# A change to a kernel

A Trainium2 kernel in raw Bass. Each change is traced through the code before it is run; then its result is given, and at the end why.

## The inputs

The reference program's inputs, by name, type and shape:

~~~text
L0_attn_h: float32 [8, 512, 256]
L0_attn_W0: float32 [256, 768]
L0_attn_W1: float32 [256, 768]
L0_ffn_centroids: float32 [8, 256]
L0_ffn_gamma: float32 [8, 256]
L0_ffn_beta: float32 [8, 256]
L0_ffn_W1: float32 [8, 1024, 256]
L0_ffn_b1: float32 [8, 1024]
L0_ffn_W2: float32 [8, 256, 1024]
L0_ffn_b2: float32 [8, 256]
L1_attn_xw: float32 [256]
L1_attn_rW: float32 [256, 256]
L1_attn_kW: float32 [256, 256]
L1_attn_vW: float32 [256, 256]
L1_attn_gW: float32 [256, 256]
L1_attn_r_la: float32 [64, 256]
L1_attn_r_lb: float32 [256, 64]
L1_attn_r_ll: float32 [256]
L1_attn_k_la: float32 [64, 256]
L1_attn_k_lb: float32 [256, 64]
L1_attn_k_ll: float32 [256]
L1_attn_v_la: float32 [64, 256]
L1_attn_v_lb: float32 [256, 64]
L1_attn_v_ll: float32 [256]
L1_attn_g_la: float32 [64, 256]
L1_attn_g_lb: float32 [256, 64]
L1_attn_g_ll: float32 [256]
L1_attn_d_la: float32 [64, 256]
L1_attn_d_lb: float32 [256, 64]
L1_attn_d_ll: float32 [256]
L1_attn_ln_w: float32 [16]
L1_attn_ln_b: float32 [16]
L1_attn_oW: float32 [256, 256]
L1_attn_init_state: float32 [16, 16, 16]
L1_attn_u: float32 [256]
L1_ffn_w_ln1: float32 [256]
L1_ffn_Wq: float32 [256, 1024]
L1_ffn_Wkva: float32 [256, 64]
L1_ffn_Wkvb: float32 [32, 512]
L1_ffn_Wo: float32 [1024, 256]
L1_ffn_w_ln2: float32 [256]
L1_ffn_Wgate: float32 [256, 8]
L1_ffn_expert_bias: float32 [8]
L1_ffn_Wg: float32 [8, 256, 128]
L1_ffn_Wu: float32 [8, 256, 128]
L1_ffn_Wd: float32 [8, 128, 256]
L1_ffn_sWg: float32 [1, 256, 128]
L1_ffn_sWu: float32 [1, 256, 128]
L1_ffn_sWd: float32 [1, 128, 256]
~~~

## The kernel

This version passes the check below. Parts that the changes do not touch are left out, as marked.

~~~python
from contextlib import ExitStack
import concourse.bass as bass
import numpy as np
from concourse import mybir
F32 = mybir.dt.float32
BF16 = mybir.dt.bfloat16
I32 = mybir.dt.int32
U32 = mybir.dt.uint32
ALU = mybir.AluOpType
ACT = mybir.ActivationFunctionType
X = mybir.AxisListType.X
P = 128
B, T, D = 8, 512, 256
NT = T // P
KD = D // P
TILES = B * NT
E, F = 8, 1024
FC = F // P
ROW = D + 1
SLOTS = TILES + E - 1
# ... lines 21 to 30 left out
for _name, _n in (("ident", P), ("before", P), ("ones", P), ("iota", E), ("slot", SLOTS),
# ... lines 32 to 42 left out
def constants():
    c = np.zeros((P, NCONST), np.float32)
    def put(name, a):
        at, n = CONST[name]
        c[:, at:at + n] = a
    p = np.arange(P)
    put("ident", np.eye(P))
    put("before", p[:, None] < p[None, :])
    put("ones", 1.0)
    put("iota", np.arange(E)[None, :])
    put("slot", np.arange(SLOTS)[None, :] * P)
    red = np.zeros((P, HD // 4, 32), np.float32)
    spread = np.zeros((P, P), np.float32)
    mean = np.zeros((P, P), np.float32)
# ... lines 57 to 70 left out
    cos, sin = np.ones((P, T), np.float32), np.zeros((P, T), np.float32)
    for base in (ND, ND + 64):
        for r in range(RD):
            cos[base + r] = np.cos(ang[:, r // 2])
            sin[base + r] = np.sin(ang[:, r // 2]) * (1.0 if r % 2 else -1.0)
    put("cos", cos)
    put("sin", sin)
    return c
class Arena:
    def __init__(self, tensor, at=0):
        self.tensor, self.at = tensor, at
    def take(self, *shape):
        n = 1
        for s in shape:
            n *= s
        view = self.tensor[:, self.at:self.at + n]
        self.at += n
        assert self.at <= self.tensor.shape[1], self.at
        if len(shape) == 2:
            return view.rearrange("p (a b) -> p a b", a=shape[0])
        if len(shape) == 3:
            return view.rearrange("p (a b c) -> p a b c", a=shape[0], b=shape[1])
        return view
class Steps:
    def __init__(self, base):
        self.base, self.n = base, 0
# ... lines 97 to 108 stand in the diff
        mv = mem.take(NT, 2)
# ... lines 110 to 127 stand in the diff
        padded, ends, starts = spare.take(E), spare.take(E), spare.take(E)
# ... lines 129 to 145 stand in the diff
        gru_sig = sem("gru_sig")
        gru_read = sem("gru_read")
        gru_step = sem("gru_step")
        gru_scan = sem("gru_scan")
        kept_h = sem("kept_h")
        h_ready = sem("h_ready")
        s_turned = sem("s_turned")
        s_out = sem("s_out")
        s_stored = sem("s_stored")
        chain = sem("chain")
        route_mm = sem("route_mm")
        route_read = sem("route_read")
        pos_done = sem("pos_done")
        alpha_done = sem("alpha_done")
# ... lines 160 to 199 stand in the diff
            def turn_in(b):
# ... lines 201 to 231 stand in the diff
                                                       h2[:, m, i * P:(i + 1) * P], ident)
                    last.then_inc(s_turned, 1)
            def ranks():
                pe.wait_ge(chain, 4)
                oh = onehot.rearrange("p t e -> p (t e)")
                for n, name in enumerate(("before", "ones")):
# ... lines 238 to 328 stand in the diff
                nc.vector.memset(var_eps, EPS)
                for i in range(NT):
                    nc.vector.bn_aggr(mv[:, i, :], stats[:, i, :]).then_inc(dve_step, 1)
                for i in range(NT):
# ... lines 333 to 380 stand in the diff
                nc.vector.tensor_reduce(top, scores, X, ALU.max).then_inc(top_done, 1)
                v.wait_ge(top_done, 1)
                nc.vector.tensor_tensor(cand, scores, top.rearrange("p (t o) -> p t o", o=1).broadcast_to([P, TILES, E]),
                                        ALU.is_ge).then_inc(chain, 1)
                v.wait_ge(chain, link.next())
                iota = const[:, CONST["iota"][0]:CONST["iota"][0] + E].rearrange("p (o e) -> p o e", o=1).broadcast_to([P, TILES, E])
                nc.vector.scalar_tensor_tensor(cand, cand, -float(E), iota, ALU.mult, ALU.add).then_inc(chain, 1)
                v.wait_ge(chain, link.next())
                nc.vector.tensor_reduce(first, cand, X, ALU.min).then_inc(chain, 1)
                v.wait_ge(chain, link.next())
                nc.vector.tensor_tensor(onehot, cand, first.rearrange("p (t o) -> p t o", o=1).broadcast_to([P, TILES, E]),
                                        ALU.is_equal).then_inc(chain, 1)
                link.next()
            def positions():
                v.wait_ge(route_mm, 1)
                rank = bank[6][:, 0:TILES * E].rearrange("p (t e) -> p t e", e=E)
                counts = bank[7][:, 0:TILES * E].rearrange("p (t e) -> p t e", e=E)
                one = const[:, CONST["ones"][0]:CONST["ones"][0] + TILES]
                for e in range(E):
                    last = nc.vector.tensor_tensor_scan(incl[:, :, e], one, counts[:, :, e], 0.0, ALU.mult, ALU.add)
                last.then_inc(chain, 1)
                v.wait_ge(chain, link.next())
                nc.vector.tensor_tensor(excl, incl, counts, ALU.subtract).then_inc(chain, 1)
                nc.vector.tensor_scalar_add(pad_i, incl[:, TILES - 1, :], float(P - 1)).then_inc(chain, 1)
                link.next()
                v.wait_ge(chain, link.next())
                nc.vector.tensor_tensor(excl, excl, rank, ALU.add).then_inc(route_read, 1)
                nc.vector.tensor_single_scalar(pad_i, pad_i, 7, ALU.arith_shift_right).then_inc(chain, 1)
                v.wait_ge(chain, link.next())
                nc.vector.tensor_scalar_mul(padded, pad_i, float(P)).then_inc(chain, 1)
                v.wait_ge(chain, link.next())
                nc.vector.tensor_tensor_scan(ends, one[:, 0:E], padded, 0.0, ALU.mult, ALU.add).then_inc(chain, 1)
                v.wait_ge(chain, link.next())
                nc.vector.tensor_tensor(starts, ends, padded, ALU.subtract).then_inc(chain, 1)
                v.wait_ge(chain, link.next())
                v.wait_ge(route_read, 1)
                nc.vector.tensor_tensor(excl, excl, starts.rearrange("p (o e) -> p o e", o=1).broadcast_to([P, TILES, E]),
                                        ALU.add).then_inc(chain, 1)
                v.wait_ge(chain, link.next())
                nc.vector.tensor_tensor(excl, excl, onehot, ALU.mult).then_inc(chain, 1)
                v.wait_ge(chain, link.next())
                nc.vector.tensor_reduce(posf, excl, X, ALU.add).then_inc(chain, 1)
                v.wait_ge(chain, link.next())
                nc.vector.memset(pos_all[:, TILES:TILES + NT], 0)
                nc.vector.tensor_copy(pos_all[:, 0:TILES], posf).then_inc(pos_done, 1)
                slot = const[:, CONST["slot"][0]:CONST["slot"][0] + SLOTS].rearrange("p (t o) -> p t o", o=1).broadcast_to([P, SLOTS, E])
                nc.vector.tensor_tensor(slot_ge, slot, ends.rearrange("p (o e) -> p o e", o=1).broadcast_to([P, SLOTS, E]),
                                        ALU.is_ge).then_inc(chain, 1)
                v.wait_ge(chain, link.next())
                nc.vector.tensor_reduce(slot_e, slot_ge, X, ALU.add).then_inc(chain, 1)
                v.wait_ge(chain, link.next())
# ... lines 432 to 455 stand in the diff
            g.wait_ge(half_set, 1)
# ... lines 457 to 494 stand in the diff
        def sem(name):
            return ctx.enter_context(nc.semaphore("b_" + name))
        xs = [mem.take(ROW) for _ in range(RING)]
        n_tok = mem.take(D)
        stats, mv = mem.take(6), mem.take(2)
        var_eps, rstd, neg_half = mem.take(1), mem.take(1), mem.take(1)
        nT = [mem.take(KD, P) for _ in range(2)]
        z_sb = mem.take(F)
        hT = mem.take(FC, P)
        f_sb = [mem.take(D) for _ in range(2)]
        g_sb = [mem.take(D) for _ in range(RING)]
        gamma, beta = mem.take(E * KD), mem.take(E * KD)
        b1 = mem.take(E * FC)
        b2 = mem.take(E * D)
        turn_bank, z_bank, zT_bank, out_bank = bank[0], bank[1:3], bank[3:5], bank[5:7]
        small_in = sem("small_in")
        xs_in = [sem(f"xs_in{u}") for u in range(RING)]
        var_done = sem("var_done")
        stat_step = sem("stat_step")
        rstd_done = sem("rstd_done")
        n_done = sem("n_done")
        n_turned = sem("n_turned")
        nT_done = sem("nT_done")
# ... lines 518 to 531 left out
        def tiles(engine, tile):
            with engine.Fori(0, ROUNDS) as j:
# ... lines 534 to 537 left out
        def expert_of(engine, k):
            return engine.value_load(tile_expert[0:1, bass.ds(k, 1)], min_val=0, max_val=E - 1)
        @block.sync
        def _(sp):
            for dst, name in ((gamma, "gammaT"), (beta, "betaT"), (b1, "b1T")):
                sp.dma_start(dst, io[name][:, :]).then_inc(small_in, 16)
            sp.dma_start(b2[0:1, :], io["b2row"][:, :]).then_inc(small_in, 16)
            for k in range(RING):
                sp.dma_start(xs[k], dram["sorted"][k * P:(k + 1) * P, :]).then_inc(xs_in[k], 16)
            for dst, src in loads:
                sp.dma_start(dst, src).then_inc(weights_in, 16)
            def store(k, u):
                sp.wait_ge(g_done, k + 1 + 2)
                sp.dma_start(dram["g"][bass.ds(k * P, P), :], g_sb[u]).then_inc(g_stored[u], 16)
            with sp.Fori(0, ROUNDS) as j:
                for u in range(RING):
                    k = RING * j + u
                    store(k, u)
                    sp.dma_start(xs[u], dram["sorted"][bass.ds((k + RING) * P, P), :]).then_inc(xs_in[u], 16)
            for u in range(REST):
                store(RING * ROUNDS + u, u)
# ... lines 559 to 562 left out
        def _(pe):
            ident = const[:, 0:P]
            ones_row = const[0:1, CONST["ones"][0]:CONST["ones"][0] + P]
            def turn_norm(k):
                pe.wait_ge(n_done, k + 1)
                if not (isinstance(k, int) and k == 0):
                    pe.wait_ge(nT_done, k)
                for c in range(KD):
                    last = nc.tensor.transpose(turn_bank[:, c * P:(c + 1) * P], n_tok[:, c * P:(c + 1) * P], ident)
                last.then_inc(n_turned, 1)
            def expand(k, u):
                e = expert_of(pe, k)
                pe.wait_ge(nT_done, k + 1)
                for half in range(2):
                    for c in range(KD):
                        last = nc.tensor.matmul(z_bank[half][:, :], nT[u % 2][:, c, :],
                                                w1s[:, bass.ds(e * (KD * F) + (c * F + half * 512), 512)],
# ... lines 580 to 598 left out
            pe.wait_ge(ffn_loaded, 16 * 2 * E)
# ... lines 600 to 612 left out
        def _(act):
            act.sem_inc(g_done, 2)
            for u in range(RING):
                act.sem_inc(g_stored[u], 16)
            def z_out(k):
                act.wait_ge(z_mm, k + 1)
                nc.scalar.activation(z_sb[:, 0:512], z_bank[0][:, :], ACT.Copy).then_inc(z_left, 1)
# ... lines 620 to 639 left out
        def _(v):
            v.sem_inc(f_done, 2)
            v.wait_ge(small_in, 64)
            def norm(k, u):
                step = Steps(2 * k)
                v.wait_ge(xs_in[u % RING], 4 * k - (4 * (u % RING) - 16))
                nc.vector.bn_stats(stats, xs[u % RING][:, 0:D]).then_inc(stat_step, 1)
                v.wait_ge(stat_step, step.next())
                nc.vector.memset(var_eps, EPS)
                nc.vector.bn_aggr(mv, stats).then_inc(stat_step, 1)
                v.wait_ge(stat_step, step.next())
                nc.vector.tensor_scalar_add(var_eps, mv[:, 1:2], EPS).then_inc(var_done, 1)
                v.wait_ge(rstd_done, k + 1)
                nc.vector.tensor_scalar(n_tok, xs[u % RING][:, 0:D], mv[:, 0:1], rstd, ALU.subtract, ALU.mult).then_inc(n_done, 1)
# ... lines 654 to 670 left out
            def finish(k, u):
                v.wait_ge(out_mm, k + 1)
                v.wait_ge(g_done, k + 1)
                nc.vector.scalar_tensor_tensor(f_sb[u % 2], out_bank[u % 2][:, 0:D], xs[u][:, D:D + 1], xs[u][:, 0:D],
                                               ALU.mult, ALU.add).then_inc(f_done, 1)
# ... lines 676 to 691 left out
        def _(g):
            g.memset(neg_half, -0.5).then_inc(n_set := sem("neg_set"), 1)
            g.wait_ge(n_set, 1)
            with g.Fori(0, SLOTS) as k:
                g.wait_ge(var_done, k + 1)
                nc.gpsimd.tensor_tensor(rstd, var_eps, neg_half, ALU.pow).then_inc(rstd_done, 1)
PAIR = {"r": (0, 0), "k": (0, 64), "v": (1, 0), "g": (1, 64), "d": (2, 0), "w": (2, 64)}
MIX_ORDER = "drkvg"
# ... lines 700 to 709 left out
COPIES = 4
# ... lines 711 to 717 left out
    steps, at = [[]], 0
# ... lines 719 to 728 left out
        self.at = {name: n for n, (name, _) in enumerate(table)}
# ... lines 730 to 732 left out
        self.order = {who: [x for x, w in table if w == who] for who in "avh"}
# ... lines 734 to 771 left out
    for dst, name in ([(w["la_w"], "laT"), (w["kva_w"], "kva2"), (w["q_w"], "L1_ffn_Wq"), (w["o_w"], "oWT"),
                       (w["gate_w"], "L1_ffn_Wgate")] + [(w["rkvg_w"][x], x + "WT") for x in "rkvg"]):
        loads.append((dst, io[name].rearrange("(k p) n -> p k n", p=P)))
    return w, loads
def phase_c(nc, io, dram, mem, const, psum, bank, pos_all, second, second_loads, weights_in, out):
    with ExitStack() as ctx:
        def sem(name):
            return ctx.enter_context(nc.semaphore("c_" + name))
# ... lines 780 to 790 left out
        at = 0
# ... lines 792 to 800 left out
        x2, xn = mem.take(NT, D), mem.take(NT, D)
# ... lines 802 to 818 left out
        stats, mv = mem.take(NT, 6), mem.take(NT, 2)
        var_eps, rstd, ssq, rms = mem.take(NT), mem.take(NT), mem.take(NT), mem.take(NT)
# ... lines 821 to 831 left out
        x_in, s_in, g_in = early.take(NT, D), early.take(NT, D), early.take(NT, D)
# ... lines 833 to 847 left out
        xn_turned, xnT_left, xnT_right = sem("xn_turned"), sem("xnT_left"), sem("xnT_right")
        x2_kept = sem("x2_kept")
        copy_in = [sem(f"copy_in{i}") for i in range(COPIES)]
# ... lines 851 to 858 left out
        xn_done, ssq_done, ms_done, rms_done, xb_done = (sem(x) for x in ("xn_done", "ssq_done", "ms_done", "rms_done", "xb_done"))
# ... lines 860 to 869 left out
        (s_mm, s_max, s_exp, s_inv, inv_wide, s_turn, s_keep, kv_done, scan_done, prod_done, red_mm, y_read, pv_mm, inv_mm, y_raw,
         y_out) = (sem(x) for x in ("score_mm", "max", "exp", "rowinv", "inv_wide", "turn", "keep", "kv", "scan", "prod",
# ... lines 872 to 881 left out
        def _(sp):
            def load(dst, src):
                sp.dma_start(dst, src).then_inc(weights_in, 16)
            sp.dma_start(x_in, io["L0_attn_h"][0].rearrange("(i p) d -> p i d", p=P)).then_inc(x_loaded, 16)
            sp.dma_start(s_in, dram["s"][0:T, :].rearrange("(i p) d -> p i d", p=P)).then_inc(x_loaded, 16)
# ... lines 887 to 890 left out
            def load_sequence(b):
                sp.dma_start(x_in, x_rows[bass.ds(b * T, T), :].rearrange("(i p) d -> p i d", p=P)).then_inc(x_loaded, 16)
                sp.dma_start(s_in, dram["s"][bass.ds(b * T, T), :].rearrange("(i p) d -> p i d", p=P)).then_inc(x_loaded, 16)
            def store_sequence(b):
                sp.wait_ge(out_ready, b + 1 + 1)
                sp.dma_start(out_rows[bass.ds(b * T, T), :].rearrange("(i p) d -> p i d", p=P), acc).then_inc(stored, 16)
# ... lines 897 to 901 left out
            def copy_value(b, n):
                m, at = n // HD, rho(0, n % HD)
                sp.wait_ge(kv_done, UNITS * b + n + 1)
                sp.dma_start(copies[n % COPIES],
                             dram["v"][m, at:at + HG, :].unsqueeze(0).broadcast_to([HD, HG, T])
                             ).then_inc(copy_in[n % COPIES], 16)
# ... lines 908 to 911 left out
            def sequence(b, last):
                for m in range(KD):
                    sp.wait_ge(a_read, pre.read(b, f"pr_v{m}"))
                    sp.dma_start(dram["v"][m], proj["v"][:, m, :]).then_inc(v_out, 16)
                for n in range(STATES - 1):
                    first_column(b, n)
                sp.wait_ge(v_out, 16 * KD * b + 16 * KD)
                first_column(b, STATES - 1)
                for n in range(UNITS):
                    copy_value(b, n)
                    if n > STATES:
                        first_column(b, n - 1)
                    if n == EARLY + COPIES and not last:
                        sp.wait_ge(pv_mm, GROUPS * b + 2 * GROUPS)
                        load_sequence(b + 1)
                first_column(b, UNITS - 1)
                store_sequence(b)
# ... lines 929 to 934 left out
        def _(pe):
            ident = const[:, 0:P]
# ... lines 937 to 942 left out
            def product(b, name, pairs, rows=slice(0, P)):
                begin(b, name, pre, pre_read)
                dst = bank[pre.bank(name)]
# ... lines 946 to 948 left out
            def turn(dst, src, name, b, table, sems, signal):
# ... lines 950 to 957 left out
            def project(b, x):
                src = mix[MIX_ORDER.index(x) % 2]
# ... lines 960 to 974 left out
            def scores(b, i):
# ... lines 976 to 1029 left out
            def turn_head(b):
                pe.wait_ge(xn_done, b + 1)
                for k, name in enumerate((last_g, last_u)):
                    for i in range(NT):
                        last = nc.tensor.transpose(bank[post.bank(name)][:, i * P:(i + 1) * P], xn[:, i, k * P:(k + 1) * P], ident)
                    last.then_inc(xn_turned, 1)
# ... lines 1036 to 1049 left out
            def before_attention(b, ended):
                pe.wait_ge(lerp_done, b + 1)
                for name, at, n in (("rk", 0, 2), ("vg", 2, 2), ("d", 4, 1)):
                    product(b, "la_" + name, [(la_w[:, k, at * LORA:(at + n) * LORA], lerp[:, k, :]) for k in range(KD)],
                            rows=slice(0, n * LORA))
                    pe.wait_ge(v_read2, len(post.order["v"]) * b + 1)
# ... lines 1056 to 1096 left out
            def attention(b, final):
# ... lines 1098 to 1106 left out
                def wo(half, odd, groups):
                    dst = bank[post.bank(f"wo{half}")]
# ... lines 1109 to 1174 left out
            pe.wait_ge(weights_in, 16 * NW)
# ... lines 1176 to 1183 left out
            pe.sem_inc(pv_mm, GROUPS)
# ... lines 1185 to 1192 left out
        def _(act):
            def square_head(b):
                act.wait_ge(xn_done, b + 1)
# ... lines 1196 to 1198 left out
            def right_head(b):
                act.wait_ge(xn_turned, 2 * b + 2)
                nc.scalar.activation(xnT[:, 1, :], bank[post.bank(last_u)][:, :], ACT.Copy).then_inc(xnT_right, 1)
            square_head(0)
            right_head(0)
            act.sem_inc(a_read, 1)
            act.sem_inc(a_read2, 1)
            act.sem_inc(stored, 16)
            act.wait_ge(weights_in, 16 * NW)
            q_by_head = q_w.rearrange("p k (h c) -> p k h c", c=64)
            for k in range(KD):
                nc.scalar.activation(q_by_head[:, k, :, ND:64], q_by_head[:, k, :, ND:64], ACT.Copy, scale=0.125).then_inc(q_folded, 1)
# ... lines 1211 to 1217 left out
            def take(b, name, dst, func, **kw):
                act.wait_ge(made, pre.made(b, name))
                rows = slice(LORA, 2 * LORA) if name == "la_dd" else slice(0, dst.shape[0])
                return nc.scalar.activation(dst, bank[pre.bank(name)][rows, :], func, **kw)
# ... lines 1222 to 1227 left out
            def before_attention(b):
# ... lines 1229 to 1233 left out
                for x in "rkv":
                    for m in range(KD):
                        take(b, f"pr_{x}{m}", proj[x][:, m, :], ACT.Copy).then_inc(a_read, 1)
                    if x == "v":
                        for m in range(KD):
                            take(b, f"lb_w{m}", proj["w"][:, m, :], ACT.Exp, bias=VEC["ll_w"][:, m:m + 1]).then_inc(a_read, 1)
                            act.wait_ge(a_read, pre.read(b, f"lb_w{m}"))
                            nc.scalar.activation(proj["w"][:, m, :], proj["w"][:, m, :], ACT.Exp, scale=-1.0).then_inc(w_step, 1)
                act.wait_ge(out_ready, b + 1)
                for m in range(KD):
                    take(b, f"pr_g{m}", proj["g"][:, m, :], ACT.Copy).then_inc(a_read, 1)
                nc.scalar.activation(x2, s_in, ACT.Copy).then_inc(x2_kept, 1)
                take(b, "xb1", xbT[:, 1, :], ACT.Copy, scale=VEC["w_ln1"][:, 1:2]).then_inc(a_read, 1)
                act.wait_ge(made, pre.made(b, "lat"))
                nc.scalar.activation(lat_tok.rearrange("p t c -> p (t c)"), bank[pre.bank("lat")][:, 0:NT * ND], ACT.Copy).then_inc(a_read, 1)
            def attention(b, final):
# ... lines 1250 to 1257 left out
                def keep(s):
                    i, half = s // 2, s % 2
                    h, qt = 2 * (i // NT) + half, i % NT
                    act.wait_ge(s_turn, STEPS * b + (s + 1))
                    if h >= HGROUP and h % HGROUP == 0 and qt == 0:
                        act.wait_ge(pv_mm, GROUPS * b + h // HGROUP + GROUPS)
                    nc.scalar.activation(turned[h % HGROUP][:, 0:qt + 1, qt * P:(qt + 1) * P],
                                         bank[5 + half][:, 0:(qt + 1) * P].rearrange("p (k c) -> p k c", c=P),
                                         ACT.Copy).then_inc(s_keep, 1)
# ... lines 1267 to 1308 left out
        def _(v):
# ... lines 1310 to 1427 left out
            def unit(b, n):
                scan(b, n)
                if n + 1 < UNITS:
                    outer(b, n + 1)
# ... lines 1432 to 1437 left out
            def before_attention(b, ended):
# ... lines 1439 to 1462 left out
                def rotate(n):
                    name, rows = ("ckv", P) if n == 0 else (f"q{n - 1}", P)
                    dst = ckvT if n == 0 else qT[:, n - 1, :]
                    src = bank[pre.bank(name)]
# ... lines 1467 to 1489 left out
            def attention(b, final):
# ... lines 1491 to 1560 left out
                def hidden(e):
# ... lines 1562 to 1581 left out
                for e in range(ME + 1):
                    if e < ME:
                        hidden(e + 1)
                    for half, name in enumerate("ab"):
# ... lines 1586 to 1590 left out
                        for i in (2 * half, 2 * half + 1):
                            src = bank[post.bank(f"d{e}{name}")][:, (i % 2) * D:(i % 2 + 1) * D]
# ... lines 1593 to 1611 left out
        def _(g):
            g.memset(neg_half, -0.5).then_inc(pool_set, 1)
            g.wait_ge(pool_set, 1)
            def gather(b):
# ... lines 1616 to 1618 left out
                for i in range(NT):
                    g.indirect_dma_start(out=g_in[:, i, :], out_offset=None, in_=dram["g"][:, :],
                                         in_offset=bass.IndirectOffsetOnAxis(ap=idx[:, i:i + 1], axis=0)).then_inc(g_loaded, 16)
# ... lines 1622 to 1626 left out
            def before_attention(b):
# ... lines 1628 to 1631 left out
                for n in range(1 + NH // 2):
                    name, rows = ("ckv", P) if n == 0 else (f"q{n - 1}", P)
                    dst = ckvT if n == 0 else qT[:, n - 1, :]
# ... lines 1635 to 1692 left out
def build(nc, io, out):
    with ExitStack() as ctx:
        def scratch(name, shape):
            return nc.dram_tensor(name, shape, F32, kind="Internal").ap()
        dram = {"sorted": scratch("sorted_rows", (6 * (B - 1) * P, ROW)),
# ... lines 1698 to 1700 left out
        arena = ctx.enter_context(nc.sbuf_tensor("arena", [P, 53200], F32))
        psum = ctx.enter_context(nc.psum_tensor("bank", [P, 8 * 512], F32))
        bank = [psum[:, i * 512:(i + 1) * 512] for i in range(8)]
        ffn_loaded = ctx.enter_context(nc.semaphore("ffn_loaded"))
        mem = Arena(arena)
        const = mem.take(NCONST_A)
        pos_all = mem.take(TILES + NT).bitcast(U32)
# ... lines 1708 to 1710 left out
        w1s = mem.take(E * KD * F)
        w2s = mem.take(E * FC * D)
        assert 6 * (B - 1) >= SLOTS + 1
        spare = Arena(arena, w_at + (E - 1) * KD * F)
# ... lines 1715 to 1719 left out
        weights_in = ctx.enter_context(nc.semaphore("weights_in"))
# ... lines 1721 to 1725 left out
def kernel(**inputs):
# ... lines 1727 to 1735 left out
    order = np.zeros(P, np.int64)
# ... lines 1737 to 1764 left out
    arrays, io = {}, {}
    for name in IN_NAMES:
        arrays["in_" + name] = np.ascontiguousarray(a[name])
        io[name] = nc.dram_tensor("in_" + name, arrays["in_" + name].shape, F32, kind="ExternalInput").ap()
# ... lines 1769 to 1772 left out
~~~

## The check

Each version is built for the chip and then run in the instruction-level simulator with its race detector on. The run must end, and the outputs must be finite and agree with the reference within bounds. A version can fail by a data race, a semaphore race, a deadlock, NaN or inf, wrong values, a read of memory that it has not written, or a refusal by the build. The simulator fills memory that was never written with NaN and refuses most reads of bytes that still belong to an earlier tile.

## Change 1, to the kernel above

~~~diff
--- before.py
+++ after.py
@@ -97,12 +97,19 @@
     def next(self):
         self.n += 1
         return self.base + self.n
+def units_in_order():
+    order = []
+    for s in range(B + 1):
+        for u in (0, 2, 1, 3):
+            b = s - u // 2
+            if 0 <= b < B:
+                order.append((b, u))
+    return order
+UNIT_AT = {bu: n for n, bu in enumerate(units_in_order())}
 def phase_a(nc, io, dram, mem, spare, const, bank, w1s, w2s, pos_all, tile_expert, ffn_loaded):
     with ExitStack() as ctx:
         def sem(name):
             return ctx.enter_context(nc.semaphore("a_" + name))
-        x_sb = mem.take(NT, D)
-        xn = x_sb
         xn_all = mem.take(TILES, ROW)
         zeros = mem.take(ROW)
         stats = mem.take(NT, 6)
@@ -110,18 +117,17 @@
         var_eps = mem.take(NT)
         rstd = mem.take(NT)
         neg_half = mem.take(NT)
-        h0 = mem.take(KD, T)
-        h1 = mem.take(KD, T)
-        h2 = spare.take(KD, T)
-        gru_w = [mem.take(KD, 3 * D) for _ in range(2)]
+        h1 = [mem.take(KD, T) for _ in range(2)]
+        h2 = mem.take(KD, T)
         cent = mem.take(KD, E)
-        sig_hidden, sig_gate = mem.take(T), mem.take(T)
-        sig = [[sig_hidden, sig_gate, mem.take(T), mem.take(T), spare.take(T)] for _ in range(2)]
-        scanned = mem.take(T)
+        sig = [[mem.take(T) for _ in range(5)] for _ in range(2)]
         s_tok = mem.take(NT, D)
         scores = mem.take(TILES, E)
         top = mem.take(TILES)
-        cand, onehot, incl, excl = (spare.take(TILES, E) for _ in range(4))
+        scratch = Arena(spare.tensor, spare.at)
+        h0 = [spare.take(KD, T) for _ in range(2)]
+        gru_w = [spare.take(KD, 3 * D), mem.take(KD, 3 * D)]
+        cand, onehot, incl, excl = (scratch.take(TILES, E) for _ in range(4))
         slot_ge = spare.take(SLOTS, E)
         first, posf = spare.take(TILES), spare.take(TILES)
         pad_i = spare.take(E).bitcast(I32)
@@ -129,17 +135,15 @@
         slot_e = spare.take(SLOTS)
         const_in = sem("const_in")
         weights_in = sem("weights_in")
-        x_in = sem("x_in")
+        x_in = [sem(f"x_in{b}") for b in range(B)]
         zeroed = sem("zeroed")
         zeros_set = sem("zeros_set")
         half_set = sem("half_set")
         xn_done = sem("xn_done")
         dve_step = sem("dve_step")
         rstd_done = sem("rstd_done")
-        xn_kept = sem("xn_kept")
         xn_turned = sem("xn_turned")
-        h0_left = sem("h0_left")
-        h0_right = sem("h0_right")
+        h0_done = sem("h0_done")
         score_mm = sem("score_mm")
         scores_read = sem("scores_read")
         gru_mm = sem("gru_mm")
@@ -160,40 +164,41 @@
         top_done = sem("top_done")
         scattered = sem("scattered")
         NPER = 2 * NT + 1
+        ROUTED = B - 1
         block = ctx.enter_context(nc.Block())
         h_rows = io["L0_attn_h"].rearrange("b t d -> (b t) d")
+        def rows_of(b):
+            return xn_all[:, b * NT:(b + 1) * NT, 0:D]
+        def source(b, u):
+            return h0[b % 2] if u < 2 else h1[b % 2]
         @block.sync
         def _(sp):
-            sp.dma_start(x_sb, h_rows[0:T, :].rearrange("(i p) d -> p i d", p=P)).then_inc(x_in, 16)
+            def load_x(b):
+                sp.dma_start(rows_of(b), h_rows[b * T:(b + 1) * T, :].rearrange("(i p) d -> p i d", p=P)).then_inc(x_in[b], 16)
+            def expert_weights(e):
+                sp.dma_start(w1s[:, e * KD * F:(e + 1) * KD * F].rearrange("p (k f) -> p k f", k=KD),
+                             io["W1T"][e * D:(e + 1) * D, :].rearrange("(k p) f -> p k f", p=P)).then_inc(ffn_loaded, 16)
+                sp.dma_start(w2s[:, (E - 1 - e) * FC * D:(E - e) * FC * D].rearrange("p (k f) -> p k f", k=FC),
+                             io["W2T"][e * F:(e + 1) * F, :].rearrange("(k p) f -> p k f", p=P)).then_inc(ffn_loaded, 16)
+            load_x(0)
             sp.dma_start(const, io["const"][:, 0:NCONST_A]).then_inc(const_in, 16)
-            for layer in range(2):
-                sp.dma_start(gru_w[layer], io[f"L0_attn_W{layer}"].rearrange("(k p) n -> p k n", p=P)).then_inc(weights_in, 16)
+            sp.dma_start(gru_w[0], io["L0_attn_W0"].rearrange("(k p) n -> p k n", p=P)).then_inc(weights_in, 16)
             sp.dma_start(cent, io["centT"].rearrange("(k p) n -> p k n", p=P)).then_inc(weights_in, 16)
+            load_x(1)
+            sp.dma_start(gru_w[1], io["L0_attn_W1"].rearrange("(k p) n -> p k n", p=P)).then_inc(weights_in, 16)
             sp.wait_ge(zeros_set, 1)
-            def expert_weights(e):
-                sp.dma_start(w1s[:, bass.ds(e * KD * F, KD * F)].rearrange("p (k f) -> p k f", k=KD),
-                             io["W1T"][bass.ds(e * D, D), :].rearrange("(k p) f -> p k f", p=P)).then_inc(ffn_loaded, 16)
-                sp.dma_start(w2s[:, bass.ds((E - 1) * FC * D - e * (FC * D), FC * D)].rearrange("p (k f) -> p k f", k=FC),
-                             io["W2T"][bass.ds(e * F, F), :].rearrange("(k p) f -> p k f", p=P)).then_inc(ffn_loaded, 16)
-            with sp.Fori(0, B - 1) as b:
-                sp.wait_ge(xn_kept, b + 1)
-                sp.wait_ge(xn_turned, 2 * b + 2)
-                sp.dma_start(x_sb, h_rows[bass.ds(b * T + T, T), :].rearrange("(i p) d -> p i d", p=P)).then_inc(x_in, 16)
+            for b in range(B - 1):
+                if b + 2 < B:
+                    load_x(b + 2)
+                sp.wait_ge(gru_mm, UNIT_AT[b, 0] + 1)
                 expert_weights(b)
                 for z in range(6):
-                    sp.dma_start(dram["sorted"][bass.ds((6 * b + z) * P, P), :], zeros).then_inc(zeroed, 16)
-            sp.wait_ge(h_ready, 4 * B + 2)
-            sp.wait_ge(s_turned, 2 * B)
+                    sp.dma_start(dram["sorted"][(6 * b + z) * P:(6 * b + z + 1) * P, :], zeros).then_inc(zeroed, 16)
+            sp.wait_ge(gru_mm, UNIT_AT[B - 1, 1] + 1)
+            sp.wait_ge(h_ready, UNIT_AT[B - 1, 1] + 1)
             sp.wait_ge(chain, ROUTE_STEPS)
             sp.wait_ge(pos_done, 1)
             expert_weights(B - 1)
-        def sequences(engine, body):
-            body(0)
-            with engine.Fori(1, B - 1) as b:
-                body(b)
-            body(B - 1)
-        def is_(b, n):
-            return isinstance(b, int) and b == n
         @block.tensor
         def _(pe):
             ident = const[:, 0:P]
@@ -201,31 +206,37 @@
                 pe.wait_ge(xn_done, NT * b + NT)
                 for k in range(KD):
                     for i in range(NT):
-                        last = nc.tensor.transpose(bank[6 + k][:, i * P:(i + 1) * P], xn[:, i, k * P:(k + 1) * P], ident)
+                        last = nc.tensor.transpose(bank[6 + k][:, i * P:(i + 1) * P], xn_all[:, b * NT + i, k * P:(k + 1) * P], ident)
                     last.then_inc(xn_turned, 1)
             def score(b):
-                pe.wait_ge(h0_left, b + 1)
-                pe.wait_ge(h0_right, b + 1)
+                pe.wait_ge(h0_done, KD * b + KD)
                 for i in range(NT):
                     for k in range(KD):
-                        last = nc.tensor.matmul(bank[6][:, i * E:(i + 1) * E], h0[:, k, i * P:(i + 1) * P], cent[:, k, :],
+                        last = nc.tensor.matmul(bank[6][:, i * E:(i + 1) * E], h0[b % 2][:, k, i * P:(i + 1) * P], cent[:, k, :],
                                                 start=(k == 0), stop=(k == KD - 1))
                 last.then_inc(score_mm, 1)
-            def banks_free(b, u):
-                pe.wait_ge(gru_sig, 20 * b + 5 * u + 5)
-                pe.wait_ge(gru_read, 4 * b + u + 1)
-            def gru_half(b, u, k):
-                layer, m, s = u // 2, u % 2, 3 * (u % 2)
-                src = h0 if layer == 0 else h1
-                for q in range(3):
-                    last = nc.tensor.matmul(bank[s + q][:, :], gru_w[layer][:, k, q * D + m * P:q * D + (m + 1) * P],
-                                            src[:, k, :], start=(k == 0), stop=(k == KD - 1))
-                if k == KD - 1:
-                    last.then_inc(gru_mm, 1)
+            def unit(b, u):
+                n, layer, m = UNIT_AT[b, u], u // 2, u % 2
+                if n >= 2:
+                    pe.wait_ge(gru_sig, 5 * (n - 2) + 5)
+                    pe.wait_ge(gru_read, n - 1)
+                if layer == 0:
+                    pe.wait_ge(h0_done, KD * b + KD)
+                else:
+                    pe.wait_ge(h_ready, UNIT_AT[b, 1] + 1)
+                if b == 0 and m == 0:
+                    pe.wait_ge(weights_in, 32 if layer == 0 else 48)
+                for k in range(KD):
+                    for q in range(3):
+                        last = nc.tensor.matmul(bank[3 * (n % 2) + q][:, :], gru_w[layer][:, k, q * D + m * P:q * D + (m + 1) * P],
+                                                source(b, u)[:, k, :], start=(k == 0), stop=(k == KD - 1))
+                last.then_inc(gru_mm, 1)
             def turn_out(b):
-                pe.wait_ge(h_ready, 4 * b + 4 + 2)
-                pe.wait_ge(scores_read, b + 1)
+                pe.wait_ge(h_ready, UNIT_AT[b, 3] + 1)
+                pe.wait_ge(scores_read, min(b + 3, B))
                 for half in range(2):
+                    if b:
+                        pe.wait_ge(s_out, 2 * (b - 1) + half + 1)
                     for i in (2 * half, 2 * half + 1):
                         for m in range(KD):
                             last = nc.tensor.transpose(bank[6 + half][:, (i % 2) * D + m * P:(i % 2) * D + (m + 1) * P],
@@ -238,91 +249,90 @@
                     at = CONST[name][0]
                     last = nc.tensor.matmul(bank[6 + n][:, 0:TILES * E], const[:, at:at + P], oh, start=True, stop=True)
                 last.then_inc(route_mm, 1)
-            def sequence(b):
-                banks_free(b, 0)
-                if is_(b, B - 1):
+            pe.wait_ge(const_in, 16)
+            turn_in(0)
+            pe.wait_ge(weights_in, 32)
+            score(0)
+            for s in range(B + 1):
+                if s < B:
+                    unit(s, 0)
+                if s == ROUTED:
                     ranks()
-                gru_half(b, 0, 0)
-                gru_half(b, 0, 1)
-                banks_free(b, 1)
-                gru_half(b, 1, 0)
-                gru_half(b, 1, 1)
-                if not is_(b, 0):
-                    if is_(b, B - 1):
-                        pe.wait_ge(route_read, 1)
-                    else:
-                        pe.wait_ge(scores_read, b + 1)
-                    turn_out(b - 1)
-                for k in range(KD):
-                    pe.wait_ge(h_ready, 4 * b + k + 1 + 2)
-                    for u in (2, 3):
-                        if k == 0:
-                            banks_free(b, u)
-                        gru_half(b, u, k)
-                    if k == 0 and not is_(b, B - 1):
-                        pe.wait_ge(s_out, 2 * b + 2)
-                        turn_in(b + 1)
-                if not is_(b, B - 1):
-                    score(b + 1)
-            pe.wait_ge(const_in, 16)
-            pe.wait_ge(weights_in, 48)
-            turn_in(0)
-            score(0)
-            sequences(pe, sequence)
-            pe.wait_ge(s_out, 2 * B)
+                    unit(s - 1, 2)
+                    pe.wait_ge(route_read, 1)
+                    turn_out(s - 2)
+                else:
+                    if s >= 2:
+                        turn_out(s - 2)
+                    if s:
+                        unit(s - 1, 2)
+                if s < B:
+                    unit(s, 1)
+                if s + 1 < B:
+                    pe.wait_ge(scores_read, s + 1)
+                    if s >= 2:
+                        pe.wait_ge(s_out, 2 * (s - 2) + 2)
+                    turn_in(s + 1)
+                if s:
+                    unit(s - 1, 3)
+                if s + 1 < B:
+                    score(s + 1)
             turn_out(B - 1)
         @block.scalar
         def _(act):
-            act.sem_inc(gru_sig, 10)
-            act.sem_inc(s_out, 2)
-            act.sem_inc(s_stored, 16)
-            def right(b):
-                act.wait_ge(xn_turned, 2 * b + 2)
-                if not is_(b, 0):
-                    act.wait_ge(kept_h, 4 * b - 2)
-                nc.scalar.activation(h0[:, 1, :], bank[7][:, :], ACT.Copy).then_inc(h0_right, 1)
+            def copy_in(b):
+                if b >= 2:
+                    act.wait_ge(kept_h, UNIT_AT[b - 2, 1] + 1)
+                for k in range(KD):
+                    act.wait_ge(xn_turned, KD * b + k + 1)
+                    nc.scalar.activation(h0[b % 2][:, k, :], bank[6 + k][:, :], ACT.Copy).then_inc(h0_done, 1)
             def unit(b, u):
-                s = 3 * (u % 2)
-                act.wait_ge(gru_mm, 4 * b + u + 1)
-                act.wait_ge(gru_scan, 4 * b + u + 2)
-                act.wait_ge(h_ready, 4 * b + u + 1)
-                for n, (q, scale) in enumerate(((0, 1.0), (1, 1.0), (1, -1.0), (2, 1.0), (2, -1.0))):
-                    nc.scalar.activation(sig[u % 2][n], bank[s + q][:, :], ACT.Sigmoid, scale=scale).then_inc(gru_sig, 1)
+                n = UNIT_AT[b, u]
+                act.wait_ge(gru_mm, n + 1)
+                if n >= 2:
+                    act.wait_ge(h_ready, n - 1)
+                for x, (q, scale) in enumerate(((0, 1.0), (1, 1.0), (1, -1.0), (2, 1.0), (2, -1.0))):
+                    nc.scalar.activation(sig[n % 2][x], bank[3 * (n % 2) + q][:, :], ACT.Sigmoid, scale=scale).then_inc(gru_sig, 1)
             def store(b):
-                act.wait_ge(s_stored, 16 * b + 16)
+                if b:
+                    act.wait_ge(s_stored, 16 * b)
                 for half in range(2):
                     act.wait_ge(s_turned, 2 * b + half + 1)
                     nc.scalar.activation(s_tok[:, 2 * half:2 * half + 2, :],
                                          bank[6 + half][:, :].rearrange("p (i d) -> p i d", i=2), ACT.Copy).then_inc(s_out, 1)
-                act.wait_ge(s_out, 2 * b + 4)
-                act.dma_start(dram["s"][bass.ds(b * T, T), :].rearrange("(i p) d -> p i d", p=P), s_tok).then_inc(s_stored, 16)
-            def sequence(b):
-                if is_(b, B - 1):
+                act.wait_ge(s_out, 2 * b + 2)
+                act.dma_start(dram["s"][b * T:(b + 1) * T, :].rearrange("(i p) d -> p i d", p=P), s_tok).then_inc(s_stored, 16)
+            copy_in(0)
+            for s in range(B + 1):
+                if s == ROUTED:
                     act.wait_ge(top_done, 1)
                     nc.scalar.activation(xn_all[:, :, D], top, ACT.Sigmoid).then_inc(alpha_done, 1)
-                unit(b, 0)
-                unit(b, 1)
-                if not is_(b, 0):
-                    store(b - 1)
-                if not is_(b, B - 1):
-                    right(b + 1)
-                unit(b, 2)
-                unit(b, 3)
-            right(0)
-            sequences(act, sequence)
+                if s < B:
+                    unit(s, 0)
+                if s == ROUTED:
+                    unit(s - 1, 2)
+                    store(s - 2)
+                else:
+                    if s >= 2:
+                        store(s - 2)
+                    if s:
+                        unit(s - 1, 2)
+                if s < B:
+                    unit(s, 1)
+                if s + 1 < B:
+                    copy_in(s + 1)
+                if s:
+                    unit(s - 1, 3)
             store(B - 1)
-            act.wait_ge(s_stored, 16 * B + 16)
+            act.wait_ge(s_stored, 16 * B)
         @block.vector
         def _(v):
             v.memset(zeros, 0.0).then_inc(zeros_set, 1)
-            v.sem_inc(gru_read, 2)
-            v.sem_inc(gru_scan, 2)
-            v.sem_inc(h_ready, 2)
-            def norm(b):
+            def norm_stats(b):
                 step = Steps(NPER * b)
-                v.wait_ge(x_in, 16 * b + 16)
+                v.wait_ge(x_in[b], 16)
                 for i in range(NT):
-                    nc.vector.bn_stats(stats[:, i, :], x_sb[:, i, :]).then_inc(dve_step, 1)
+                    nc.vector.bn_stats(stats[:, i, :], rows_of(b)[:, i, :]).then_inc(dve_step, 1)
                 for i in range(NT):
                     got = step.next()
                 v.wait_ge(dve_step, got)
@@ -333,48 +343,42 @@
                     got = step.next()
                 v.wait_ge(dve_step, got)
                 nc.vector.tensor_scalar_add(var_eps, mv[:, :, 1], EPS).then_inc(dve_step, 1)
+            def norm_apply(b):
                 v.wait_ge(rstd_done, b + 1)
                 for i in range(NT):
-                    nc.vector.tensor_scalar(xn[:, i, :], x_sb[:, i, :], mv[:, i, 0:1], rstd[:, i:i + 1],
+                    nc.vector.tensor_scalar(rows_of(b)[:, i, :], rows_of(b)[:, i, :], mv[:, i, 0:1], rstd[:, i:i + 1],
                                             ALU.subtract, ALU.mult).then_inc(xn_done, 1)
-            def left(b):
-                v.wait_ge(xn_turned, 2 * b + 1)
-                if not is_(b, 0):
-                    v.wait_ge(kept_h, 4 * b - 2)
-                nc.vector.tensor_copy(h0[:, 0, :], bank[6][:, :]).then_inc(h0_left, 1)
             def read_scores(b):
                 v.wait_ge(score_mm, b + 1)
-                nc.vector.tensor_copy(scores.rearrange("p t e -> p (t e)")[:, bass.ds(b * NT * E, NT * E)],
+                nc.vector.tensor_copy(scores.rearrange("p t e -> p (t e)")[:, b * NT * E:(b + 1) * NT * E],
                                       bank[6][:, 0:NT * E]).then_inc(scores_read, 1)
             def unit(b, u):
-                hidden = bank[3 * (u % 2)]
-                s_hid, s_gate, s_rest, s_proj, kept = sig[u % 2]
-                at, n = 20 * b + 5 * u + 10, 4 * b + u
-                link = Steps(12 * b + 3 * u)
-                v.wait_ge(gru_sig, at + 1)
-                nc.vector.tensor_scalar_min(s_hid, s_hid, 0.5).then_inc(gru_step, 1)
-                v.wait_ge(gru_step, link.next())
-                nc.vector.scalar_tensor_tensor(s_hid, hidden[:, :], 0.0, s_hid, ALU.max, ALU.add).then_inc(gru_read, 1)
-                v.wait_ge(gru_read, n + 1 + 2)
-                v.wait_ge(gru_sig, at + 2)
+                n = UNIT_AT[b, u]
+                hidden = bank[3 * (n % 2)]
+                s_hid, s_gate, s_rest, s_proj, kept = sig[n % 2]
+                v.wait_ge(gru_sig, 5 * n + 1)
+                nc.vector.scalar_tensor_tensor(s_hid, hidden[:, :], 0.5, s_hid, ALU.add, ALU.max).then_inc(gru_read, 1)
+                v.wait_ge(gru_read, n + 1)
+                v.wait_ge(gru_sig, 5 * n + 2)
                 nc.vector.tensor_tensor(s_gate, s_hid, s_gate, ALU.mult).then_inc(gru_step, 1)
-                v.wait_ge(gru_step, link.next())
-                v.wait_ge(gru_sig, at + 3)
-                v.wait_ge(h_ready, n + 2)
-                nc.vector.tensor_tensor_scan(scanned, s_rest, s_gate, 0.0, ALU.mult, ALU.add).then_inc(gru_scan, 1)
-                v.wait_ge(gru_scan, n + 1 + 2)
-                v.wait_ge(gru_sig, at + 4)
-                nc.vector.tensor_tensor(scanned, scanned, s_proj, ALU.mult).then_inc(gru_step, 1)
-                v.wait_ge(gru_step, link.next())
-                if is_(b, B - 1):
-                    v.wait_ge(gru_sig, at + 5)
-                    if u == 1:
-                        v.wait_ge(h0_right, b + 1)
-                    src = h0 if u < 2 else h1
-                    nc.vector.tensor_tensor(kept, kept, src[:, u % 2, :], ALU.mult).then_inc(kept_h, 1)
+                v.wait_ge(gru_step, 2 * n + 1)
+                v.wait_ge(gru_sig, 5 * n + 3)
+                nc.vector.tensor_tensor_scan(s_hid, s_rest, s_gate, 0.0, ALU.mult, ALU.add).then_inc(gru_scan, 1)
+                v.wait_ge(gru_scan, n + 1)
+                v.wait_ge(gru_sig, 5 * n + 4)
+                nc.vector.tensor_tensor(s_hid, s_hid, s_proj, ALU.mult).then_inc(gru_step, 1)
+                v.wait_ge(gru_step, 2 * n + 2)
+                if n > UNIT_AT[ROUTED, 0]:
+                    v.wait_ge(gru_sig, 5 * n + 5)
+                    nc.vector.tensor_tensor(kept, kept, source(b, u)[:, u % 2, :], ALU.mult).then_inc(kept_h, 1)
                 v.wait_ge(kept_h, n + 1)
-                dst = h1 if u < 2 else h2
-                nc.vector.tensor_tensor(dst[:, u % 2, :], scanned, kept, ALU.add).then_inc(h_ready, 1)
+                if u < 2:
+                    dst = h1[b % 2]
+                else:
+                    dst = h2
+                    if b:
+                        v.wait_ge(s_turned, 2 * b)
+                nc.vector.tensor_tensor(dst[:, u % 2, :], s_hid, kept, ALU.add).then_inc(h_ready, 1)
             link = Steps(0)
             def hottest():
                 v.wait_ge(scores_read, B)
@@ -432,24 +436,28 @@
                 nc.vector.tensor_scalar_min(tile_expert, slot_e, float(E - 1)).then_inc(chain, 1)
                 v.wait_ge(chain, link.next())
                 assert link.n == ROUTE_STEPS
-            def sequence(b):
-                if is_(b, B - 1):
+            norm_stats(0)
+            norm_apply(0)
+            read_scores(0)
+            for s in range(B + 1):
+                if s == ROUTED:
                     hottest()
+                if s + 1 < B:
+                    norm_stats(s + 1)
+                if s == ROUTED:
                     positions()
-                unit(b, 0)
-                if not is_(b, B - 1):
-                    norm(b + 1)
-                unit(b, 1)
-                if not is_(b, B - 1):
-                    left(b + 1)
-                unit(b, 2)
-                unit(b, 3)
-                if not is_(b, B - 1):
-                    read_scores(b + 1)
-            norm(0)
-            left(0)
-            read_scores(0)
-            sequences(v, sequence)
+                if s < B:
+                    unit(s, 0)
+                if s + 1 < B:
+                    norm_apply(s + 1)
+                if s:
+                    unit(s - 1, 2)
+                if s < B:
+                    unit(s, 1)
+                if s:
+                    unit(s - 1, 3)
+                if s + 1 < B:
+                    read_scores(s + 1)
         @block.gpsimd
         def _(g):
             g.memset(neg_half, -0.5).then_inc(half_set, 1)
@@ -457,38 +465,31 @@
             def norm(b):
                 g.wait_ge(dve_step, NPER * b + NPER)
                 nc.gpsimd.tensor_tensor(rstd, var_eps, neg_half, ALU.pow).then_inc(rstd_done, 1)
-            def keep(b):
-                g.wait_ge(xn_done, NT * b + NT)
-                nc.gpsimd.tensor_copy(xn_all[:, bass.ds(b * NT, NT), 0:D], xn).then_inc(xn_kept, 1)
             def unit(b, u):
-                src = h0 if u < 2 else h1
-                if u >= 2:
-                    g.wait_ge(h_ready, 4 * b + u - 1 + 2)
+                n = UNIT_AT[b, u]
+                if u < 2:
+                    g.wait_ge(h0_done, KD * b + u + 1)
                 else:
-                    g.wait_ge(h0_left if u == 0 else h0_right, b + 1)
-                g.wait_ge(gru_sig, 20 * b + 5 * u + 5 + 10)
-                nc.gpsimd.tensor_tensor(sig[u % 2][4], sig[u % 2][4], src[:, u % 2, :], ALU.mult).then_inc(kept_h, 1)
-            def scatter(t0, t1):
-                for t in range(t0, t1):
-                    g.indirect_dma_start(out=dram["sorted"][:, :],
-                                         out_offset=bass.IndirectOffsetOnAxis(ap=pos_all[:, t:t + 1], axis=0),
-                                         in_=xn_all[:, t, :], in_offset=None).then_inc(scattered, 16)
-            def sequence(b):
-                if is_(b, B - 1):
-                    g.wait_ge(zeroed, 16 * 6 * (B - 1))
-                    g.wait_ge(alpha_done, 1)
-                    g.wait_ge(pos_done, 1)
-                    scatter(0, TILES)
-                else:
-                    unit(b, 0)
-                    norm(b + 1)
-                    unit(b, 1)
-                    keep(b + 1)
-                    unit(b, 2)
-                    unit(b, 3)
+                    g.wait_ge(h_ready, UNIT_AT[b, u - 2] + 1)
+                g.wait_ge(gru_sig, 5 * n + 5)
+                nc.gpsimd.tensor_tensor(sig[n % 2][4], sig[n % 2][4], source(b, u)[:, u % 2, :], ALU.mult).then_inc(kept_h, 1)
             norm(0)
-            keep(0)
-            sequences(g, sequence)
+            for s in range(ROUTED):
+                norm(s + 1)
+                unit(s, 0)
+                if s:
+                    unit(s - 1, 2)
+                unit(s, 1)
+                if s:
+                    unit(s - 1, 3)
+            unit(ROUTED, 0)
+            g.wait_ge(zeroed, 16 * 6 * (B - 1))
+            g.wait_ge(alpha_done, 1)
+            g.wait_ge(pos_done, 1)
+            for t in range(TILES):
+                g.indirect_dma_start(out=dram["sorted"][:, :],
+                                     out_offset=bass.IndirectOffsetOnAxis(ap=pos_all[:, t:t + 1], axis=0),
+                                     in_=xn_all[:, t, :], in_offset=None).then_inc(scattered, 16)
             g.wait_ge(scattered, 16 * TILES)
 def phase_b(nc, io, dram, mem, const, bank, w1s, w2s, tile_expert, ffn_loaded, loads, weights_in):
     with ExitStack() as ctx:
~~~

### Trace

1. The diff, hunk by hunk:
- `units_in_order` and `UNIT_AT`: a new skewed order of GRU units.
- Buffers: `x_sb` and `scanned` go. `h0` and `h1` are doubled, with `h0` and `gru_w[0]` in `spare`. `h2` moves to `mem`. `sig` has ten private buffers. `cand`, `onehot`, `incl` and `excl` go through `scratch` over the start of `spare`.
- Semaphores: `x_in` becomes one per b, `h0_done` replaces left and right, `xn_kept` goes.
- Sync: loads go straight to `xn_all`; `weights_in` is fed by `gru_w[0]`, `cent`, `gru_w[1]`; the expert loads are unrolled.
- PE: banks `3*(n%2)+q`, new `weights_in` waits of 32 and 48, new place of `turn_out`.
- ACT: `copy_in` takes both halves; the initial increments go.
- Vector: `norm` is split, the two steps that make `s_hid` from the hidden bank are fused into one, the scan runs into `s_hid`, and there is a `s_turned` wait for `h2`.
- Pool: `keep` goes; units are reordered, with `unit(7,0)` before the scatter.

2. Order by hand. s=0 gives (0,0)=0, (0,1)=1. s=1 gives (1,0)=2, (0,2)=3, (1,1)=4, (0,3)=5. In general (s,0)=4s-2, (s-1,2)=4s-1, (s,1)=4s, (s-1,3)=4s+1. s=7 gives 26 to 29, s=8 gives (7,2)=30, (7,3)=31. PE, ACT and Vector call units in this order; Pool covers 0 to 26, and Vector takes the product for `n > 26`. All counts match.

3. Space. `mem` changes by -1024 (x_sb), -2048+2048 (h0 out, second h1 in), +1024 (h2), -1536 (gru_w[0]), -3584+5120 (sig, scanned) = 0 floats. `spare`: 2048 (h0) + 1536 + 312 (slot_ge) + 64 + 8 + 24 + 39 = 4031. Expert 7 owns 2048 floats of w1s, then w2s slot 0 with 2048 more, 4096 in all when they adjoin as the consecutive `take` calls show. Experts 0 to 6 do not touch that range.

4. Does `scratch` hurt live data? Four times 256 floats cover exactly `h0[0]`. Its last content is b=6. `hottest` at s=7 follows `unit(6,1)` (n=24), whose PE and Pool reads are behind `gru_sig` and `kept_h`, and `scores_read` 8 is past `score(6)`. b=7 uses `h0[1]`. Closed by `v.wait_ge(kept_h, n + 1)` and `v.wait_ge(scores_read, B)`.

5. Does expert 7's load land on `gru_w[0]` or `h0[1]` while read? `sp.wait_ge(gru_mm, UNIT_AT[B - 1, 1] + 1)` is 29, past the last layer 0 matmul. `h_ready` 29 covers Vector's last h0 read; `chain` and `pos_done` cover the routing buffers.

6. GRU buffers. PE n waits for `gru_sig` 5(n-2)+5 and `gru_read` n-1: n=2 waits for 5 and 1, n=31 for 150 and 30. Both readers of that bank group have finished. ACT waits for `h_ready` n-1 before refilling `sig[n % 2]`. Vector reads the hidden bank after `gru_sig` 5n+1, when ACT has left that bank. `max(x+0.5, sigmoid(x))` equals `max(x,0)+min(sigmoid(x),0.5)` on both signs. The scan into `s_hid` waits for `gru_step` 2n+1, so the product that read it is complete.

7. h1 and h2. `h1[b%2]` is written at n=4b-2; its last readers are n=4b-3 of sequence b-2, behind that unit's `gru_sig` and `kept_h`. `h2` is rewritten after `s_turned` 2b. At s=7 PE runs `unit(6,2)` before `turn_out(5)`; Vector n=27 waits for 12. `turn_out(5)` needs `h_ready` 26, `route_read` and `s_out` 10, none of which needs n=27. No cycle. At s=8 `turn_out(6)` needs `h_ready` 30, already given at s=7.

8. Banks 6 and 7. At s=0 `turn_in(1)` waits for `scores_read` 1; `score(1)` waits for `h0_done` 4. At s=2 `turn_out(0)` needs `scores_read` 3, and `turn_in(3)` needs `s_out` 2. At s=6 `turn_in(7)` needs `s_out` 10, then `score(7)`; `ranks` is behind `chain` 4, hence `scores_read` 8. `turn_out(5)` is behind `route_read`. Each reader is done.

9. Norm and stores. `norm_stats(s+1)` follows `norm_apply(s)`, which waited for Pool's `rstd_done`, so `var_eps` is free. `x_in[b]` has one DMA each. `s_stored` 16b precedes the overwrite of `s_tok`. `kept_h` changes producer at 27 only after Vector waited for 27. The scatter is behind `pos_done` and `alpha_done`; the zero rows are all awaited with 16*6*7.

10. The weights. Sync issues, with no wait in between:
`sp.dma_start(gru_w[0], ...).then_inc(weights_in, 16)`
`sp.dma_start(cent, ...).then_inc(weights_in, 16)`
`load_x(1)`
`sp.dma_start(gru_w[1], ...).then_inc(weights_in, 16)`
The first wait in Sync, `sp.wait_ge(zeros_set, 1)`, stands after all three. PE has `pe.wait_ge(weights_in, 32)` before `score(0)`, and again 32 in `unit(0,0)`. The removed code had `pe.wait_ge(weights_in, 48)`, the full total.

11. Can 32 be reached otherwise? Three increments of 16 are in flight. `cent` and `gru_w[1]` also make 32, and so do partial sums over the three. The Trainium skill, on DMA, states that completion is not FIFO per issuing engine, and that two DMAs in flight sharing a semaphore let a later one's early increments fill an earlier one's count. Is `gru_w[1]` held back by something tied to PE's wait? Nothing stands before its issue. Does another wait cover `gru_w[0]` or `cent`? `const_in` and `xn_done` cover const and x only. So the wait can be met by different increments, and the matmuls may read `cent` or `gru_w[0]` before they land. The wait for 48 before `unit(0,2)` comes too late for them.

12. Weighing. Buffers, banks and cycles close in steps 3 to 9. Step 11 leaves an open fault at the first weight use: a threshold of 32 on a semaphore with 48 outstanding from three unordered DMAs. The ambiguity exists on every schedule, since it lies in the increments, and the data race on `gru_w[0]` or `cent` is its consequence. The forecast is a semaphore race on `weights_in`; the doubt left is whether the detector treats DMAs of one queue as ordered.

Verdict before the run: it fails with a semaphore race (chance of passing: 21 in 100).

### Result

The version failed with a semaphore race.

~~~text
SemaphoreRace: PE (I-147) waits for semaphore $102 a_weights_in >= 32, which can be met by SP (I-54) (incremented it to 16), SP (I-55) (incremented it to 32) and also by SP (I-55) (incremented it to 32), SP (I-57) (incremented it to 48): on hardware the wait may pass after either.
~~~

## Trying a fix

Step 11 found it: PE (I-147) waits for 32 on `a_weights_in`. SP I-54 and I-55 are likely `gru_w[0]` and `cent`, and I-57 `gru_w[1]`, with `load_x(1)` between. The repair here gives `gru_w[1]` its own semaphore, so that 32 is a full total.

~~~diff
--- before.py
+++ after.py
@@ -136,4 +136,5 @@
         const_in = sem("const_in")
         weights_in = sem("weights_in")
+        layer1_in = sem("layer1_in")
         x_in = [sem(f"x_in{b}") for b in range(B)]
         zeroed = sem("zeroed")
@@ -186,5 +187,5 @@
             sp.dma_start(cent, io["centT"].rearrange("(k p) n -> p k n", p=P)).then_inc(weights_in, 16)
             load_x(1)
-            sp.dma_start(gru_w[1], io["L0_attn_W1"].rearrange("(k p) n -> p k n", p=P)).then_inc(weights_in, 16)
+            sp.dma_start(gru_w[1], io["L0_attn_W1"].rearrange("(k p) n -> p k n", p=P)).then_inc(layer1_in, 16)
             sp.wait_ge(zeros_set, 1)
             for b in range(B - 1):
@@ -226,5 +227,8 @@
                     pe.wait_ge(h_ready, UNIT_AT[b, 1] + 1)
                 if b == 0 and m == 0:
-                    pe.wait_ge(weights_in, 32 if layer == 0 else 48)
+                    if layer == 0:
+                        pe.wait_ge(weights_in, 32)
+                    else:
+                        pe.wait_ge(layer1_in, 16)
                 for k in range(KD):
                     for q in range(3):
~~~

Only `gru_w[0]` and `cent` now feed `weights_in`, so 32 needs both in full. `unit(0, 2)` waits for 16 on `layer1_in`, which has one DMA, and `unit(0, 3)` follows it on PE. The patch takes one more semaphore and no buffer space, and adds no cycle, since Sync issues the load without waiting for PE. The remaining risk is a fault in the reordered units or the shared `spare` range that the early stop hid; steps 3 to 9 hold on a recount. Chance of passing: 86 in 100.

The patched version passed the check.

The run confirms that 32 on `weights_in` can now come only from both of its loads, and that no hidden fault showed behind it in the simulator; the patched version was not run on a chip. The patch cures the fault. It gives up no overlap and no part of the change: all three loads are still issued without a wait between them. The 32 wait in `unit(0, 0)` stays and only repeats the one before `score(0)`.

## Why change 1 failed

The deciding rule is on the Trainium skill's DMA page: each of the up to 16 engines adds its own increment when its share has landed, and a later DMA can finish first. A count of 32 out of 48 therefore names no particular pair of loads.

In the earlier kernel `pe.wait_ge(weights_in, 48)`, the full total, stood before any use. On a chip matmuls could read `cent` or `gru_w[0]` before the data has landed; not run.

The trace in hindsight. The forecast before the first run was right, and steps 10 and 11 decided it; both hold and rest on no left-out line. The recount holds: 4031 floats in `spare` against 4096, units 26 to 29 at s=7, and `gru_sig` 150 for n=31. The failing run settles the doubt in step 12 for this wait: the checker does not treat the increments of these three DMAs, all issued by SP, as ordered on `weights_in`. The patched version keeps the new buffers and unit order, which supports steps 3 to 9 in the simulator only. Step 3 placed w2s next to w1s from the printed `take` calls; that `spare` starts at expert 7's part of w1s rests also on `w_at`, whose definition is left out. Step 3 is wrong in two of its amounts: `h0` out of `mem` and the second `h1` into it are 1024 floats each, not 2048. Its sum of 0 stands, but the remark in the fix that steps 3 to 9 hold on a recount does not cover these amounts.

To carry over. When a full-total wait on a semaphore shared by several DMAs is split into earlier partial waits, check whether a DMA that a wait does not count can add to the semaphore before that wait has passed. If it can, give the loads needed first a semaphore that this DMA does not increment, or order its increments after the wait or after the increments that the wait counts.
